# A change to a kernel

A Trainium2 kernel in raw Bass. Each change is traced through the code before it is run; then its result is given, and at the end why.

## The inputs

From the reference program:

~~~python
kernel_name = 'mk_flamingo_gated_d4_seqx_r8_5b54b5'
~~~

The reference program's inputs, by name, type and shape:

~~~text
x: float32 [32, 128, 128]
ctx_2048: float32 [32, 128, 256]
itok_Bx1_68_817: int32 [32, 1]
mask_BxS2_ik0: int32 [32, 128]
mask_BxS2_if0: int32 [32, 128]
g_xattn: float32 [4]
g_ffn: float32 [4]
L0_xattn_b: float32 [128]
L0_ffn_w1_w: float32 [512, 128]
L0_ffn_w1_s: float32 [512]
L0_ffn_w2_w: float32 [512, 128]
L0_ffn_w2_s: float32 [512]
L0_ffn_h1_w: float32 [512, 512]
L0_ffn_h1_s: float32 [512]
L0_ffn_h2_w: float32 [512, 512]
L0_ffn_h2_s: float32 [512]
L0_ffn_w3_w: float32 [128, 512]
L0_ffn_w3_s: float32 [128]
L1_xattn_w_qkv: float32 [384, 128]
L1_xattn_w_proj: float32 [128, 128]
L1_xattn_b_proj: float32 [128]
L1_ffn_g1: float32 [128]
L1_ffn_g2: float32 [128]
L1_ffn_w_down: float32 [128, 64]
L1_ffn_wq: float32 [64, 64]
L1_ffn_wk: float32 [64, 64]
L1_ffn_wv: float32 [64, 64]
L1_ffn_w_up: float32 [64, 128]
L1_ffn_router_w: float32 [128, 8]
L1_ffn_w1: float32 [8, 128, 256]
L1_ffn_w2: float32 [8, 256, 128]
L1_ffn_w3: float32 [8, 128, 256]
L2_xattn_b: float32 [1]
L2_ffn_gamma: float32 [128]
L2_ffn_beta: float32 [128]
L2_ffn_Wg: float32 [8, 128]
L2_ffn_bg: float32 [8]
L2_ffn_W1: float32 [8, 512, 128]
L2_ffn_b1: float32 [8, 512]
L2_ffn_W2: float32 [8, 128, 512]
L2_ffn_b2: float32 [8, 128]
L3_xattn_W_in: float32 [128, 128]
L3_xattn_b_in: float32 [128]
L3_xattn_g_res: float32 [128]
L3_xattn_g_init: float32 [256]
L3_ffn_w_gate: float32 [512, 128]
L3_ffn_w_up: float32 [512, 128]
L3_ffn_w_down: float32 [128, 512]
~~~

## The kernel

This version passes the check below. Parts that the changes do not touch are left out, as marked.

~~~python
from contextlib import ExitStack
import numpy as np
import concourse.bass as bass
from concourse import mybir
F32 = mybir.dt.float32
BF16 = mybir.dt.bfloat16
I32 = mybir.dt.int32
U32 = mybir.dt.uint32
F32R = mybir.dt.float32r
ALU = mybir.AluOpType
ACT = mybir.ActivationFunctionType
AX = mybir.AxisListType
B, S, D = 32, 128, 128
NP = B // 2
NG = B // 4
# ... lines 16 to 18 left out
BLK = 256
# ... lines 20 to 22 left out
NBLK = FULL + 8
# ... lines 24 to 72 left out
LANDING = {"xs": 2800, "x": 20000, "cst": 8000, "v": 6800, "cx": 5000, "moe": 9000, "k8": 5000, "q8": 5000, "ks": 5000, "scatter": 3500, "gy": 3500, "zero": 60000}
def reckon(s):
    k = s.kind
    A = s.get("A")
    f = {
# ... lines 78 to 86 left out
        "scores": lambda: (("pe", 230 + (220 if A.bias_i is not None or A.causal else 0)), ("dve", 720)),
        "max_parts": lambda: (("dve", 1050),),
        "max_rows": lambda: (("pe", 130), ("act", 290), ("sp", 1800)),
        "weights": lambda: (("pe", 230 + (220 if A.causal else 0)), ("act", 640 if A.bias_i is None else 720)),
        "sums": lambda: (("pe", 560 * len(s.blocks)),),
# ... lines 92 to 101 left out
        "vs_ones": lambda: (("pool", 6000 if s.q is None else 1550),),
# ... lines 103 to 159 left out
class Plan:
    def __init__(self):
# ... lines 162 to 167 left out
        self.by = {}
# ... lines 169 to 171 left out
        self.end = 0
# ... lines 173 to 186 left out
    def do(self, kind, **fields):
        s = Step(kind=kind, **fields)
        self.steps.append(s)
        chain = reckon(s)
# ... lines 191 to 193 left out
        if chain[0][0] != "pe":
            need += [u.full for u in uses if u.full and u.full not in self.fresh]
        t = self.ready(need)
        for e, ns in chain:
            times[e] = self.clock[e] = t = max(self.clock[e], t + 100) + ns
        self.first, self.end = chain[0][0], t
        outs = [*self.fresh, *([s.done] if "done" in s else []), *[u.drained for u in uses if u.by in times]]
        for c in outs:
            if c:
                self.at[c] = self.landing(c[0]) + t if c[0].startswith("dma") else times.get(self.by.get(c[0]), t) + (150 if self.by.get(c[0]) == "pe" else 0)
# ... lines 204 to 206 left out
    def inc(self, eng, name):
        self.count[name] = self.count.get(name, 0) + 1
        c = self.last[eng] = (name, self.count[name])
        self.by[name] = eng
        self.at[c] = self.end
# ... lines 212 to 214 left out
    def dma(self, name, n=1):
        self.count[name] = self.count.get(name, 0) + 16 * n
        c = (name, self.count[name])
        self.at[c] = self.end + self.landing(name)
        self.fresh.append(c)
        self.made.append(c)
        return c
    def use(self, bank, by, fills=True):
        n = self.turn.get(bank, 0)
        self.turn[bank] = n + 1
        before = (f"free{bank}", n) if n else None
# ... lines 226 to 229 left out
    def now(self):
        return tuple(self.last[n] for n in ("pe", "dve", "act", "pool") if self.last[n])
# ... lines 232 to 236 left out
class Engine:
    def __init__(self, handle, sems, chain):
        self.e = handle
        self.sems = sems
        self.chain = chain
# ... lines 242 to 252 left out
    def step(self, ins):
        ins.then_inc(self.sems[self.chain], 1)
        self.n += 1
        return (self.chain, self.n)
# ... lines 257 to 259 left out
class Memory:
    def __init__(self, nc, ctx, io):
# ... lines 262 to 266 left out
        self.cst = sb("cst", [128, sum(w for _, w in CST.values())])
        self.X = sb("X", [128, B, D])
# ... lines 269 to 274 left out
        self.U = sb("U", [128, B, D])
# ... lines 276 to 289 left out
        self.cols = sb("cols", [128, sum(w for _, w in COLS)])
# ... lines 291 to 357 left out
        def scratch(name, n=128):
            return nc.dram_tensor(name, [NP, 6, n, 256], BF16, kind="Internal").ap()
        self.scratch = {n: scratch(n) for n in ("sc_k", "sc_q0", "sc_q1", "sc_q3", "sc_s")}
        self.scratch |= {n: scratch(n, 64) for n in ("sc_f0", "sc_f1")}
        self.tok_rows = nc.dram_tensor("tok_rows", [SPARE + 8 * BLK, 128], F32, kind="Internal").ap()
        self.y_rows = [[nc.dram_tensor(f"y_rows{i}{h}", [NBLK * BLK, 128], F32, kind="Internal").ap() for h in range(2)] for i in range(2)]
# ... lines 364 to 366 left out
        self.buf = [[self.block_buffers(self.CF, 2048, self.CF[:, 5120:6144], 512), self.block_buffers(self.KF, 0, self.KF[:, 3072:4096], 512)],
                    [self.block_buffers(self.CF, 0, HBF[:, 0:2048], 1024)] * 2]
        self.buf[0][0].work, self.buf[0][1].work = self.CF[:, 5120:6144], self.KF[:, 3072:4096]
        self.buf[1][0].work = HBF[:, 3072:4096]
# ... lines 371 to 382 left out
        self.xf3 = [F[:, o:o + 512] for F, o, *_ in lanes]
        self.hT = [F[:, o + 512:o + 1024] for F, o, *_ in lanes]
        self.qn = [a[:, 0:256].bitcast(BF16) for a in self.hT]
        self.qT = [a[:, 256:512].bitcast(BF16) for a in self.hT]
        self.H = [[F[:, o + 512 * j:o + 512 * j + 512] for j in range(4)] for _, _, F, o, _, _ in lanes]
        self.q2 = [F[:, o:o + 1024].bitcast(BF16).rearrange("p (k w) -> p k w", k=4) for _, _, _, _, F, o in lanes]
# ... lines 389 to 394 left out
    def block_buffers(self, F, o, h, n):
        at_ = lambda first, w, k: [F[:, o + first + w * i:o + first + w * i + w] for i in range(k)]
        return Step(wc=at_(0, 512, 2), xs=at_(1024, 256, 3), xT=at_(1792, 256, 2), ys=at_(2304, 256, 3), h=[h[:, n * i:n * i + n] for i in range(2)])
# ... lines 398 to 407 left out
class Attention:
    def __init__(self, name, H, dh, vd, ctx_kb, self_kb, gi, bias_i=None, causal=False, base=0):
        self.name, self.H, self.dh, self.vd, self.gi = name, H, dh, vd, gi
        self.ctx, self.own, self.bias_i, self.causal, self.base = ctx_kb, self_kb, bias_i, causal, base
        self.R = 48 // H
        self.slots, self.side, self.every = 8, 2, 2
# ... lines 414 to 418 left out
    def at(self, p):
        return (p + self.base) % self.R
def make_plan():
    P = Plan()
    do, inc, dma, use, now = P.do, P.inc, P.dma, P.use, P.now
    side = []
# ... lines 425 to 429 left out
    def soon(fn, need=(), rank=2, tag=None, unit=None):
        at_ = next((i for i, x in enumerate(side) if x.rank > rank), len(side))
        side.insert(at_, Step(fn=fn, need=need, rank=rank, tag=tag, unit=(unit or fn).__qualname__))
    def run(x):
        side.remove(x)
# ... lines 435 to 438 left out
    def flush(tag):
        while any(x.tag == tag for x in side):
            run(next(x for x in side if x.tag == tag))
# ... lines 442 to 451 left out
    def run_side(n, rank=3):
        for k in range(n):
            x = next((x for x in side if x.rank <= rank and can(x)), None)
            if x is None:
# ... lines 456 to 458 left out
    def drain(done):
        while not done():
            if not run_side(1):
                t = min(max(P.ready(x.need() if callable(x.need) else x.need), P.clock["pe"] + 50) for x in side)
                P.idle(t)
# ... lines 464 to 472 left out
    def misc():
# ... lines 474 to 476 left out
    def chain(fns, rank=2, tag=None):
        def part(i):
            return fns[i] if isinstance(fns[i], tuple) else (fns[i], None)
        def go(i):
            P.made = []
            if part(i)[0]() is False:
                soon(lambda: go(i), later(), rank, tag)
            elif i + 1 < len(fns):
                fn, need = part(i + 1)
                soon(lambda: go(i + 1), tuple(P.made) if need is None else need, rank, tag, fn)
            else:
                fns.append(None)
        soon(lambda: go(0), part(0)[1] or (), rank, tag, part(0)[0])
    def add(line, fns, rank=2):
        if not line or line[-1] is None:
            line[:] = fns
            chain(line, rank)
# ... lines 494 to 514 left out
    def xs(b0, n):
# ... lines 516 to 518 left out
    def k_load(p):
        do("k_load", p=p, free=sp_free[p % 2])
        k_raw[p] = dma(f"dma_k{p % 2}")
    cut = (0, 4, 16, 32)
    def x_load(i):
        do("x_load", i=i, lo=cut[i], hi=cut[i + 1])
        t = dma(f"dma_x{i}")
# ... lines 526 to 530 left out
    t_cst = dma("dma_cst")
    k_load(1)
    do("ints_load")
    t_i = dma("dma_ints", 3)
# ... lines 535 to 537 left out
    t_g = dma("dma_g", 2)
    t_cols = dma("dma_cols")
    t_row1 = dma("dma_row1")
    t_w = {}
    def load_weights():
        do("weights_load")
        t_w["big"] = dma("dma_big", len(BIG))
        t_w["small"] = dma("dma_small", len(SMALL))
# ... lines 546 to 554 left out
    do("setup", cst=t_cst, ints=t_i, g=t_g, cols=t_cols, uses=biasu)
# ... lines 556 to 564 left out
    def norm_out(s, dst, free=None, done="normed", second=None, by="dve"):
        t = inc(by, f"{done}_{by}")
# ... lines 567 to 570 left out
    def transposed(k, n, need, free, scale=None, who=None):
        u = use(misc(), "act")
# ... lines 573 to 576 left out
    def split_in(src, need, which=0):
# ... lines 578 to 583 left out
    def store(parts, dests, p):
        c, t = parts
        n = sum(3 for _ in dests)
        comp_free[c] = dma(f"dma_comp{c}", n)
        do("parts_store", comp=c, need=t, dests=dests, p=p)
        return comp_free[c]
    def load_rows(A, tile, name, sc, p, need):
        n = 2 if A.dh == 16 else 1
        do("rows_load", A=A, tile=tile, name=name, sc=sc, p=p, need=need)
        return dma(f"dma_{name}{A.at(p)}", n)
    def load_v(p):
        k = p % 3
        do("v_load", p=p, k=k, free=vr_free[k])
        return dma(f"dma_v{k}")
# ... lines 598 to 608 left out
    def attention(A, prep, finish, may=lambda p, what: True, hold={}):
        H, n_s, n_st, lag = A.H, A.n_s, A.n_st, A.lag
        prepped, ready_m, wait_pv, got, coming = {}, {}, [], {}, {}
# ... lines 612 to 625 left out
        def m_turn(b, t):
            p, k = b // 2, b % 4
            u = use(misc(), "act")
            do("max_rows", A=A, b=b, k=k, need=t, use=u, free=mT_free[k], rows=prepped[p]["qk"], const=t_const)
            mcb_free[k] = u.full
            mT_free[k] = ready_m[b] = dma(f"dma_m{k}", 3)
        def st_unit(b, i):
# ... lines 633 to 641 left out
            if b2 == 1 and i == n_st - 1:
# ... lines 643 to 646 left out
                if A.own:
                    ks_free[A.at(p)] = u.full
            return (b, G, kb, slot, u.drained)
        def pv_unit(unit):
# ... lines 651 to 658 left out
            blocks = got.pop((b, G))
# ... lines 660 to 663 left out
            ts = [inc("pe", "summed") for _ in blocks]
            do("sums", A=A, b=b, G=G, blocks=[x[:2] for x in blocks], exps=tuple(x[2] for x in blocks), v=tuple(prepped[p]["v"]),
               free=pv_use[b].before if G == 0 else None)
            for (_, s, _), t in zip(blocks, ts):
                pt_free[s] = t
            if G == H // 4 - 1:
                if b2 == 1:
# ... lines 671 to 673 left out
                    if A.own:
# ... lines 675 to 677 left out
        def pv_turn(b, te):
            k = b % 2
            flush(("o", b - 1))
            u = use(misc(), "dve")
# ... lines 682 to 716 left out
        def loaded(p):
            if p - 1 in coming:
                loaded(p - 1)
# ... lines 720 to 725 left out
        def begin():
# ... lines 727 to 729 left out
        def go(hook=lambda t: None):
            drain(lambda: all(p in prepped for p in ahead))
# ... lines 732 to 734 left out
            for tstep in range(B + lag):
                hook(tstep)
                tasks = []
                if tstep < B:
# ... lines 739 to 741 left out
                order = sorted(((i + 0.5) / len(g), gi, f) for gi, g in enumerate(tasks) for i, f in enumerate(g))
# ... lines 743 to 746 left out
                for _, _, f in order:
                    r = f()
                    if r is not None:
# ... lines 750 to 753 left out
                    run_side(A.side, 2)
# ... lines 755 to 757 left out
                for pp in range(NP):
                    if load_step[pp] == tstep:
                        loaded(pp)
# ... lines 761 to 763 left out
            for b in (B - 2, B - 1):
                while any(x.tag == ("o", b) for x in side):
                    fill(next(x.need for x in side if x.tag == ("o", b)))
                    run(next(x for x in side if x.tag == ("o", b)))
        return begin, go, st_done, pv_done
    def prep_ctx(A, sc, first, given=lambda p: None):
        def prep(p):
            k = p % 2
            got = {}
            def n1():
                given(p)
                got["s"] = norm_in(("X", 2 * p), 2, xs(2 * p, 2), by="act")
            def n2():
# ... lines 777 to 790 left out
            return [n1, n2, *([lambda: k_split(p)] if first else []), qT, parts, keep, loads]
# ... lines 792 to 798 left out
    def finish_mm(n, wname, end):
        def finish(b, k, t):
            def turn():
                u = use(misc(), "act")
                do("o_turn", n=n, k=k, need=t, use=u, free=oT_free[k])
                rec_free[k] = u.full
                def mul():
                    u2 = use(misc(), "dve")
                    do("o_project", n=n, k=k, weight=wname, need=(u.drained, t_w["small"]), use=u2)
                    oT_free[k] = u2.full
                    end(b, k, u2)
# ... lines 810 to 814 left out
    AF = Attention("af", 16, 4, 4, 0, 1, None, causal=True, base=1)
    A2 = Attention("a2", 8, 16, 16, 1, 0, 2, bias_i=1)
    soon(load_weights, (), 1)
    begin0, run0, *_ = attention(A0, prep_ctx(A0, "sc_q0", True), finish_add(0))
# ... lines 819 to 826 left out
    def prep_x1(p):
        k = p % 2
        got = {}
        def n1():
            got["s"] = norm_in(("X", 2 * p), 2, xs(2 * p, 2), by="act")
        def n2():
            got["n"] = norm_out(got["s"], ("xn", k), xn_free[k], by="act")
        def n3():
            got["T"] = transposed(k, 2, got["n"], xT_free[k])
        def qk():
            ta = inc("act", "x1_q")
            u = use(misc(), "act")
# ... lines 839 to 847 left out
        def vv():
            u = use(misc(), "act")
# ... lines 850 to 858 left out
        return [n1, n2, n3, qk, parts, vv, keep, keep2, loads]
# ... lines 860 to 868 left out
    def ffn0():
        start_w = [tuple(pt_free), ()]
        now0 = now()
# ... lines 872 to 879 left out
        def n_(g):
            s = norm_in(("X", 4 * g), 4, (xs(4 * g, 4), fr["nf"]))
# ... lines 882 to 920 left out
        def add(g):
            u = use(bank(), "dve")
            do("f0_add", g=g, use=u, need=yt[g], x=xs(4 * g, 4))
# ... lines 924 to 934 left out
        for g in range(NG):
            if g + 2 < NG:
                n_(g + 2)
            if g + 1 < NG:
# ... lines 939 to 944 left out
            if g + 2 < NG:
                t_(g + 2)
            if g + 1 < NG:
                mix1(g + 1)
            down(g)
        add(NG - 1)
        end = now()
        pt_free[:] = [end] * 8
        q8_free[2], k8_free[2], ks_free[2] = inc("pool", "clear_pool"), inc("pool", "clear_pool"), inc("pool", "clear_pool")
        do("slot2_clear", need=end)
    t_zero = dma("dma_zero", 17)
    ffn0()
    pe_after_ffn0 = P.last["pe"]
    def prep_f1(p):
        k = p % 2
        got = {}
        def n1():
            got["s"] = norm_in(("X", 2 * p), 2, xs(2 * p, 2), twice="second")
        def n2():
# ... lines 964 to 966 left out
        def n3():
            got["n"] = norm_out(got["s"], ("xn", k), xn_free[k], second=(("U", 2 * p), got["u"]), by="act")
        def n4():
            got["T"] = transposed(k, 2, got["n"], xT_free[k], scale="g1")
        def cc():
            u = use(misc(), "act")
# ... lines 973 to 975 left out
        def qk():
            u = use(misc(), "dve")
# ... lines 978 to 983 left out
        def vv():
# ... lines 985 to 987 left out
            u = use(misc(), "act")
# ... lines 989 to 991 left out
        def loads():
            need = ks_free[AF.at(p)]
            if p < 3:
                do("ks_zero", A=AF, p=p, need=need)
                dma(f"dma_ks{AF.at(p)}")
# ... lines 997 to 999 left out
        return [n1, n2, n3, n4, cc, qk, parts, vv, keep, loads]
    def experts_of(i, **fields):
        return Step(i=i, placed=0, scatters=[0, 0], scattered=[None] * 2, sorted=[None] * 2, xf_free=[None] * 2, t_free=[None] * 2, stored=[None] * 2, loaded=[None] * 2, done=[None] * 2, **fields)
    E1 = experts_of(0, gi=5, chunks=2, xf=(("HB", 6), ("HB", 7)), t=(0, 1), weight="router_w", scale="g2", bcol=None, plus=None)
    E2 = experts_of(1, gi=6, chunks=4, xf=(("AT", 0), ("sp32", 0)), t=(2, 3), weight="WgT", scale="gamma", bcol="beta", plus=1e-8)
    def sorted_front(E, g):
        got, b0, k, h = {}, 4 * g, g % 2, g // 4
        def n0():
            got["s"] = norm_in(("X", b0), 4, xs(b0, 4), twice="second", by="act")
        def n1():
# ... lines 1010 to 1015 left out
        def n2():
            got["n"] = norm_out(got["s"], E.xf[k], (E.xf_free[k], E.begin), second=(("U", b0), got["u"]) if E.i else None, by="act")
        def n3():
            u = use(misc(), "act")
            do("gate_turn", g=g, xf=E.xf[k], t=E.t[k], use=u, need=got["n"], scale=E.scale, bcol=E.bcol, free=(E.t_free[k], E.begin))
            got["T"], got["turned"] = u.drained, u.full
        def n4():
            u = use(misc(), "dve")
# ... lines 1024 to 1026 left out
        def n5():
# ... lines 1028 to 1030 left out
        def n6():
# ... lines 1032 to 1035 left out
        def n8():
            u = use(misc(), "dve")
# ... lines 1038 to 1040 left out
        def base():
            d = inc("dve", "x")
            do("x_base", g=g, gi=E.gi, need=(xs(b0, 4), us(b0, 4), t_tg), done=d)
            for j in range(4):
                x_done[b0 + j] = d
        def n9(j):
            do("scatter", g=g, i=E.i, xf=E.xf[k], j=j, need=(got["n"], got["p"], t_zero, E1.loaded[h] if E.i else None))
            E.scattered[k] = dma(f"dma_scatter{k}", 2)
            if j < 3:
                return
            E.xf_free[k] = E.scattered[k], got["turned"]
            E.scatters[h] += 1
# ... lines 1053 to 1059 stand in the diff
        c = Step()
        def table():
            c.tab, c.idx = inc("dve", "block_table"), inc("dve", "y_index")
            do("block_table", i=E.i, h=h, need=(E.sorted[h], start), done=c.tab)
            do("y_index", i=E.i, h=h, done=c.idx)
        def load(j):
            if j < NBLK:
                do("block_load", i=E.i, h=h, j=j, need=(c.tab, E.sorted[h], start), free=t_full.get(j - 3))
                loaded[j] = dma(f"dma_xs{j % 3}")
        def loads():
            load(0)
            load(1)
        def first(n):
            if n:
                load(n + 1)
            if n < NBLK:
                u = use(bank(), "act")
                do("block_turn", i=E.i, h=h, j=n, use=u, need=(loaded[n], start), free=up_full.get(n - 2))
                t_full[n], turned[n] = u.full, u.drained
                w_ready[n] = inc("act", "block_w")
                do("block_weights", i=E.i, h=h, j=n, need=(c.tab, t_w), free=up_full.get(n - 2), done=w_ready[n])
        def second(n):
# ... lines 1082 to 1086 left out
                do("block_up", i=E.i, h=h, j=j, ua=ua, ub=ub, need=(turned[j], w_ready[j]), tanh=t, h_free=(down_full.get(j - 2), c.idx))
                up_full[j] = ub.full
                h_done[j] = ub.drained
                if E.i == 0:
                    do("block_gate", i=E.i, h=h, j=j, ua=ua, ub=ub, tanh=t)
            if 0 <= n - 2 < NBLK:
                j = n - 2
                u = use(bank(), "act" if E.i == 0 else "dve")
                do("block_down", i=E.i, h=h, j=j, use=u, need=(h_done[j], t_w), free=stored.get(j - 3), bias=t_2.get("b2"))
                down_full[j] = u.full
                do("block_store", i=E.i, h=h, j=j, need=u.drained)
                stored[j] = dma(f"dma_ys{j % 3}")
            if n == NBLK + 1:
                E.stored[h] = (c.idx, *(stored[NBLK - 1 - i] for i in range(3)))
                E.loaded[h] = tuple(loaded[NBLK - 1 - i] for i in range(3))
                E.done[h] = (*E.stored[h], down_full[NBLK - 1])
        return [(table, lambda: E.sorted[h]), loads, *[u for n in range(NBLK + 2) for u in (
            (lambda n=n: first(n), lambda n=n: loaded.get(n, ())),
            (lambda n=n: second(n), lambda n=n: (turned.get(n - 1, ()), w_ready.get(n - 1, ()), h_done.get(n - 2, ()))))]]
    fronts = [[], []]
    gy_free = [[None] * 8, [None] * 16]
    def gy_at(i, b):
        return b - 16 if i and b >= 16 else b % 8
    def fetch(E, b, free):
        k = gy_at(E.i, b)
        do("fetch", i=E.i, b=b, k=k, need=E.stored[b // 16], free=(free, gy_free[E.i][k]))
        return dma(f"dma_gy{E.i}{k}", 2)
# ... lines 1114 to 1118 left out
    def end_f1(b, k, u):
        do("f1_end", b=b, k=k, use=u, need=u_done[b])
        u_done[b] = u.drained
        if b % 4 == 3:
            add(fronts[b // 4 % 2], sorted_front(E1, b // 4))
    may = lambda p, what: 13 + p in st_x1 if what == "loads" else what != "vv" or 12 + p in pv_x1
    AF.slots = 6
    begin_f1, run_f1, *_ = attention(AF, prep_f1, finish_mm(64, "w_up", end_f1), may=may)
    run_x1(lambda t: begin_f1() if t == 28 else None)
    t_2 = {}
    do("moe1_load", need=pe_after_ffn0)
    t_m = dma("dma_moe1", 2)
    E1.begin = now()
# ... lines 1132 to 1144 stand in the diff
            add(fronts[b // 4 % 2], sorted_front(E2, b // 4))
# ... lines 1146 to 1152 stand in the diff
            return None
        if E1.stored[b // 16] is None or b - 8 >= added1[0]:
            return False
        got1[b] = fetch(E1, b, after_f1)
        return None
    def add1(b):
        if b < added1[0]:
            return None
        if b not in got1:
            return False
        combine(E1, b, got1[b])
        added1[0] += 1
        return None
    def given2(p):
        for b in range(added1[0], 2 * p + 2):
            fetch1(b)
            add1(b)
    do("moe2_small_load")
    t_2["bg"] = dma("dma_bg")
    do("k8_ones", need=E1.done[0])
    k8_ones = inc("act", "clear_act"), inc("pool", "clear_pool")
    q8_free[:] = [after_f1] * 6
# ... lines 1175 to 1183 stand in the diff
            drain(lambda: E1.stored[1] is not None)
# ... lines 1185 to 1195 stand in the diff
        def lane(k, w):
            free.update({f"{n}{k}": w for n in ("hT", "xf", "qn", "sil0", "sil1", "sc")})
            free.update({(n, k, j): w for n in ("h", "q2") for j in range(4)})
        lane(0, w)
        lane(1, w)
        def w0():
            do("q_load", need=w)
            tok["w"] = dma("dma_q", 3)
            tok["row0"] = dma("dma_bin")
            tok["row1"] = dma("dma_ginit")
            tok["const"] = inc("dve", "q_const")
        def m0():
            u = use(misc(), "dve")
# ... lines 1209 to 1215 left out
        def w2():
            u = use(misc(), "dve")
# ... lines 1218 to 1224 left out
        setup = [w0, m0, w1, w2, lambda: w3(0), lambda: w3(1), lambda: w3(2)]
        def context(g):
            got, c = {}, g % 2
            def c0():
                do("cx_load", g=g, c=c, free=free["cx", c])
                got["c"] = dma(f"dma_cx{c}")
            def c1():
                got["e"] = inc("dve", "ends")
                do("ends", g=g, c=c, need=(tok["bidx"], free["eb", c]), done=got["e"])
            def c2():
                u = use(misc(), "dve")
                do("end_marks", g=g, c=c, use=u, need=(got["e"], tok["const"]))
                free["eb", c] = u.full
                got["bm"] = u.drained
            def c3():
                got["s"] = norm_in(("CX", c), 4, got["c"], rms=True, by="act")
            def c4():
                u = use(misc(), "dve")
                got["gm"] = inc("dve", "picks")
                do("picks", g=g, c=c, use=u, need=got["bm"], free=free["gm", c], done=got["gm"])
            def c5():
                t = norm_out(got["s"], ("UP", c), free["up", c], by="act")
                free["cx", c] = t
                got["u"] = inc("dve", "up_scaled")
                do("up_scale", c=c, need=(t, tok["row1"]), done=got["u"])
            def c6():
                u = use(misc(), "act")
                do("depool", c=c, use=u, need=got["u"], free=free["dd", c])
                free["up", c] = u.full
                got["d"] = u.drained
            def c7():
                u = use(misc(), "dve")
                do("pick_rows", g=g, c=c, use=u, need=(got["gm"], got["d"]), free=tok["row0"])
                free["dd", c] = free["gm", c] = u.full
                tok["r", g] = u.drained
            return [c0, c1, c2, c3, c4, c5, c6, c7]
        def own(g):
# ... lines 1262 to 1265 left out
            def x0():
                got["s"] = norm_in(("X", b0), 4, xs(b0, 4), twice="both", by="act")
            def x1():
                got["x"] = norm_out(got["s"], ("xf3", k), free[f("xf")], by="act")
            def x3():
                u = use(misc(), "act")
                do("x3_turn", k=k, use=u, need=got["x"], free=free[f("hT")])
                free[f("xf")], got["h"] = u.full, u.drained
            def x4():
                if ("r", g) not in tok:
                    return False
                u = use(misc(), "dve")
                d = inc("dve", "x")
                do("x3_add", g=g, k=k, use=u, need=(got["h"], t_w["small"]), r=tok["r", g], x=(xs(b0, 4), t_tg), done=d)
# ... lines 1280 to 1282 left out
            def f0():
                got["s"] = norm_in(("X", b0), 4, xs(b0, 4), by="act")
            def f1():
# ... lines 1286 to 1294 left out
            def f3():
                u = use(misc(), "act")
                do("quant_turn", k=k, use=u, need=got["q"], free=None)
                got["qT"] = u.drained
            def up(j):
                sl = f(f"sil{j % 2}")
                ua, ub = use(misc(), "act" if silu else "dve"), use(misc(), "dve")
# ... lines 1302 to 1315 left out
            def turn(j):
                u = use(misc(), "act")
                do("h_turn", k=k, j=j, use=u, need=got["q2", j])
                free["q2", k, j], got["T", j] = u.full, u.drained
            def down(j):
                u = use(misc(), "dve")
# ... lines 1322 to 1325 left out
                if j == 3:
                    free[f("sc")] = u.drained
                    do("out_store", g=g, need=(u.drained, xs(b0, 4)))
                    dma("dma_out")
            def step(f, j):
                return lambda: f(j)
            units = [x0, x1, x3, x4, f0, f1, f2, f3, *[(step(up, j), lambda: got["qT"]) for j in range(4)], (scales, lambda: got["m"]),
                     *[(step(quant, j), lambda: got["qs"]) for j in range(4)]]
            for what, j in ((turn, 0), (turn, 1), (down, 0), (turn, 2), (down, 1), (turn, 3), (down, 2), (down, 3)):
# ... lines 1335 to 1341 stand in the diff
        k = gy_at(1, b)
        if any(gy_at(1, c) == k and c not in added2 for c in range(b)):
            return False
        got2[b] = fetch(E2, b, after_a2)
        return None
    def add2(b):
        if b not in got2:
            return False
        combine(E2, b, got2[b])
# ... lines 1351 to 1356 stand in the diff
            lane(3, E2.done[1])
        chain([(lambda b=b: fetch2(b), ()) for b in range(16 * h, 16 * h + 16)], 1 + h)
# ... lines 1359 to 1368 stand in the diff
    return P
def view(m, what):
    name, i, *rest = what if isinstance(what, tuple) else (what, 0)
    n = rest[0] if rest else 512
    if name in ("WBr", "CFr", "KFr", "QFr"):
        return {"WBr": m.WBr, "CFr": m.CFr, "KFr": m.KFr, "QFr": m.QFr}[name][:, i:i + n]
    if name in ("WB", "CF", "KF", "QF"):
        return {"WB": m.WB, "CF": m.CF, "KF": m.KF, "QF": m.QF}[name][:, i:i + n]
# ... lines 1377 to 1404 left out
def tensor_program(pe, plan, m):
# ... lines 1406 to 1414 left out
    def turn(u, src, n, need, ident, out=None):
        pe.wait_ge(need, u.before)
        o = PSB[u.bank] if out is None else out
# ... lines 1418 to 1420 left out
    def setup(s):
# ... lines 1422 to 1430 left out
    def scores(s):
        A, p, b2 = s.A, s.b // 2, s.b % 2
        tiles = [m.K8] * A.ctx + [m.KS] * A.own
        out = PSB[s.use.bank]
        extra = A.bias_i is not None or A.causal
# ... lines 1436 to 1444 left out
        if A.bias_i is not None:
# ... lines 1446 to 1454 left out
    def weights(s):
        A, p, b2 = s.A, s.b // 2, s.b % 2
        tile = ([m.K8] * A.ctx + [m.KS] * A.own)[s.kb]
# ... lines 1458 to 1467 left out
    def sums(s):
        A, p, b2 = s.A, s.b // 2, s.b % 2
        vts = [m.VA] * A.ctx + [m.VS] * A.own
        pe.wait_ge(s.exps, s.v, s.free)
        for kb, slot in s.blocks:
# ... lines 1473 to 1556 left out
    def block_turn(s):
        turn(s.use, m.buf[s.i][s.h].xs[s.j % 3], 2, s.need, C("ident"))
    def block_up(s):
        B_ = m.buf[s.i][s.h]
# ... lines 1561 to 1567 left out
    def block_down(s):
        o, h = PSB[s.use.bank], m.buf[s.i][s.h].h[s.j % 2]
        _, w, n = m.experts[s.i]
# ... lines 1571 to 1627 left out
    run_program(plan, dict(
        setup=setup, transpose_x=transpose_x, scores=scores, max_rows=max_rows, weights=weights, sums=sums, sums_turn=sums_turn, x1_qk=x1_qk,
# ... lines 1630 to 1633 left out
def run_program(plan, units):
    for s in plan.steps:
        part = units.get(s.kind)
        if part is not None:
# ... lines 1638 to 1655 left out
def vector_program(v, plan, m, cu):
    PSB, C, col, tg = m.PSB, m.C, m.col, m.tg
    e = v.e
    def setup(s):
# ... lines 1660 to 1763 left out
        v.done(e.scalar_tensor_tensor(out=m.X[:, s.b, :], in0=m.otmp[:, s.k, :], scalar=tg[:, s.gi:s.gi + 1], in1=m.X[:, s.b, :],
                                      op0=ALU.mult, op1=ALU.add), s.done)
# ... lines 1766 to 1770 left out
        v.done(e.scalar_tensor_tensor(out=m.X[:, s.b, :], in0=a, scalar=tg[:, 1:2], in1=m.X[:, s.b, :], op0=ALU.mult, op1=ALU.add), s.done)
# ... lines 1772 to 1781 left out
        v.done(e.scalar_tensor_tensor(out=m.space[s.k][:, s.m, :], in0=PSB[s.ub.bank], scalar=col("w2_s", s.m), in1=m.AT[:, s.a, :],
                                      op0=ALU.mult, op1=ALU.mult), s.ub.drained)
# ... lines 1784 to 1800 left out
    def gate_logits(s):
        L, V, E, ix = m.LG[:, s.g % 2, :, 0:8], m.LG[:, s.g % 2, :, 8:16], m.EG[:, s.g % 2], m.ix[:, s.g % 2]
        P3 = PSB[s.use.bank][:, 0:32].rearrange("p (b e) -> p b e", b=4)
        v.wait_ge(s.use.full, s.free, s.plus)
        if s.plus is None:
# ... lines 1806 to 1816 left out
    def gate_pick(s):
        bs = slice(4 * s.g, 4 * s.g + 4)
        E, ix, s0, s1 = m.EG[:, s.g % 2], m.ix[:, s.g % 2], m.small[:, 0, bs], m.small[:, 1, bs]
        M, ek = m.pick, m.ek[:, s.i, :, bs]
        v.wait_ge((v.chain, v.n), s.need)
# ... lines 1822 to 1824 left out
        number = C("blocks")[:, 0:8].unsqueeze(1).unsqueeze(1).broadcast_to([128, 2, 4, 8])
# ... lines 1826 to 1847 left out
    def block_table(s):
        work = m.buf[s.i][s.h].work if s.i == 0 else m.buf[1][0].work
# ... lines 1850 to 1855 left out
        j_ = C("blocks")[0:1, :]
# ... lines 1857 to 1859 left out
        v.wait_ge(v.step(e.tensor_scalar(F(0), F(0), 1.0 / BLK, 0.5 - 0.5 / BLK, ALU.mult, ALU.add)))
# ... lines 1861 to 1867 left out
        v.wait_ge(v.step(e.scalar_tensor_tensor(out=F(3), in0=F(1), scalar=-float(BLK), in1=first, op0=ALU.mult, op1=ALU.add)))
# ... lines 1869 to 1874 left out
        v.wait_ge(v.step(e.tensor_scalar(f(7), j_, float(BLK), None, ALU.mult)))
        v.wait_ge(v.step(e.tensor_scalar(f(5), f(5), 1.0 - (SPARE - BLK * FULL), None, ALU.add)))
        v.wait_ge(v.step(e.tensor_scalar(f(6), f(4), 7.5, None, ALU.is_lt)))
        v.wait_ge(v.step(e.tensor_tensor(f(5), f(5), f(6), ALU.mult)))
        v.wait_ge(v.step(e.tensor_scalar(f(5), f(5), float(SPARE - BLK * FULL), None, ALU.add)))
# ... lines 1880 to 1884 left out
    def y_index(s):
        work = m.buf[s.i][s.h].work if s.i == 0 else m.buf[1][0].work
        ek, pi = (a[:, s.i, :, 16 * s.h:16 * s.h + 16] for a in (m.ek, m.pidx))
        at_, wide_ = work[:, 576:608].rearrange("p (k b) -> p k b", k=2), work[:, 608:864].rearrange("p (k b e) -> p k b e", k=2, e=8)
        n8 = lambda a: a.unsqueeze(1).unsqueeze(1).broadcast_to([128, 2, 16, 8])
        v.wait_ge(v.step(e.tensor_copy(at_, pi)))
        v.wait_ge(v.step(e.tensor_tensor(wide_, ek.unsqueeze(3).broadcast_to([128, 2, 16, 8]), n8(C("blocks")[:, 0:8]), ALU.is_equal)))
        v.wait_ge(v.step(e.tensor_tensor(wide_, wide_, n8(work[:, 3 * NBLK:3 * NBLK + 8]), ALU.mult)))
# ... lines 1893 to 1895 left out
    def block_gate(s):
        h = m.buf[s.i][s.h].h[s.j % 2]
# ... lines 1898 to 1901 left out
    def block_down(s):
        if s.i == 0:
            return
        y, o = m.buf[s.i][s.h].ys[s.j % 3], PSB[s.use.bank][:, 0:256]
# ... lines 1906 to 1920 left out
        v.done(e.scalar_tensor_tensor(out=x, in0=u, scalar=tg[:, s.gi:s.gi + 1], in1=x, op0=ALU.mult, op1=ALU.add), s.done)
# ... lines 1922 to 1972 left out
        v.done(e.scalar_tensor_tensor(out=x, in0=m.RR(s.g), scalar=tg[:, 3:4], in1=x, op0=ALU.mult, op1=ALU.add), s.done)
# ... lines 1974 to 2015 left out
        v.done(e.scalar_tensor_tensor(out=x, in0=PSB[s.use.bank][:, 0:128], scalar=m.sc[:, s.k, s.j, 6:7], in1=x, op0=ALU.mult, op1=ALU.add),
               s.use.drained)
    run_program(plan, dict(
        setup=setup, norm_in=norm_in, norm_out=norm_out, split=split, v_copy=v_copy, scores=scores, max_parts=max_parts, sums_clear=sums_clear,
# ... lines 2020 to 2024 left out
def scalar_program(a, plan, m):
    PSB, C, col = m.PSB, m.C, m.col
    act = a.e.activation
    def setup(s):
# ... lines 2029 to 2051 left out
    def transpose_x(s):
        a.wait_ge(s.use.full, s.free, s.cols)
        scale = 1.0 if s.scale is None else col(s.scale) if isinstance(s.scale, str) else s.scale
# ... lines 2055 to 2060 left out
    def weights(s):
# ... lines 2062 to 2064 left out
        if A.bias_i is not None:
# ... lines 2066 to 2103 left out
    def gate_turn(s):
        a.wait_ge(s.use.full, s.free)
        f, bz = (ACT.Copy, 0.0) if s.bcol is None else (ACT.Identity, col(s.bcol))
        a.done(act(m.t_buf[s.t], PSB[s.use.bank].rearrange("p (a b) -> p a b", a=2), f, bias=bz, scale=col(s.scale)), s.use.drained)
    def gate_exp(s):
        E = m.EG[:, s.g % 2]
# ... lines 2110 to 2113 left out
    def block_turn(s):
        x, o = m.buf[s.i][s.h].xT[s.j % 2], PSB[s.use.bank][:, 0:256]
# ... lines 2116 to 2121 left out
    def block_weights(s):
        a.wait_ge(s.need, s.free)
        at_ = table(s, 1, 7 * 512)
        a.done(act(m.buf[s.i][s.h].wc[s.j % 2], m.experts[s.i][0][:, bass.ds(at_, 512)], ACT.Copy, scale=0.5 if s.i == 0 else 1.0), s.done)
    def block_up(s):
        h = m.buf[s.i][s.h].h[s.j % 2]
# ... lines 2128 to 2139 left out
    def block_down(s):
        if s.i == 0:
            a.wait_ge(s.use.full, s.free)
            a.done(act(m.buf[0][s.h].ys[s.j % 3], PSB[s.use.bank][:, 0:256], ACT.Copy, scale=2.0), s.use.drained)
# ... lines 2144 to 2147 left out
    def zero_rows(s):
        zero = m.io["zero"].rearrange("a b -> (a b)")
        for r in range(17):
            rows, n = m.tok_rows[ROWS * r:ROWS * (r + 1) if r < 16 else SPARE + 8 * BLK, :], 9216 if r < 16 else 8192
# ... lines 2152 to 2158 left out
        a.done(act(m.hT[s.k], PSB[s.use.bank], ACT.Copy, scale=col("g_res")), s.use.drained)
# ... lines 2160 to 2165 left out
        a.done(act(m.qn[s.k], m.xf3[s.k], ACT.Identity, bias=m.magic[:, 1:2]), s.done)
# ... lines 2167 to 2179 left out
    run_program(plan, dict(
        setup=setup, norm_out=norm_out, transpose_x=transpose_x, max_rows=max_rows, weights=weights, sums_copy=sums_copy, x1_qk=x1_qk, x1_v=v_out, f1_v=v_out,
# ... lines 2182 to 2184 left out
def pool_program(g, plan, m):
    C, e = m.C, g.e
    before = [None]
    def step(ins):
        before[0] = g.step(ins)
    def done(ins, count):
        before[0] = g.done(ins, count)
# ... lines 2192 to 2203 left out
    def setup(s):
# ... lines 2205 to 2211 left out
    def vs_ones(s):
        g.wait_ge(before[0], s.need)
        done(e.memset(m.VS[:, :, :] if s.q is None else m.VS[:, s.q, :], 1.0), count())
# ... lines 2215 to 2231 left out
    def fetch(s):
        g.wait_ge(s.need, s.free)
        for k in range(2):
            e.indirect_dma_start(m.gy[s.i][s.k][:, 128 * k:128 * k + 128], None, m.y_rows[s.i][s.b // 16],
# ... lines 2236 to 2289 left out
    run_program(plan, dict(setup=setup, ks_clear=ks_clear, vs_ones=vs_ones, va_ones=va_ones, slot2_clear=slot2_clear, k8_ones=k8_ones,
                           norm_in=norm_in, split=split, scatter=scatter, fetch=fetch))
def sync_program(sp, plan, m, out):
    io, S_ = m.io, sp.sems
    def load(name, dst, src):
        sp.e.dma_start(dst, src).then_inc(S_["dma_" + name], 16)
    def k_load(s):
        p = s.p
        sp.wait_ge(s.free)
        load(f"k{p % 2}", m.sp32[:, p % 2, :], io["kT"][:, 256 * p:256 * p + 256])
    def x_load(s):
        load(f"x{s.i}", m.X[:, s.lo:s.hi, :], io["x"][s.lo:s.hi].rearrange("b t d -> t b d"))
    def cst_load(s):
        load("cst", m.cst[:, :], io["cst"])
    def ints_load(s):
        load("ints", m.ints[:, 0, :], io["seq"].rearrange("b a -> a b").broadcast_to([128, 32]))
        load("ints", m.ints[:, 1, :], io["maskT"])
        load("ints", m.ints[:, 2, :], io["lensT"])
    def gates_load(s):
        load("g", m.graw[:, 0:4], io["g_xattn"].rearrange("(a n) -> a n", a=1).broadcast_to([128, 4]))
        load("g", m.graw[:, 4:8], io["g_ffn"].rearrange("(a n) -> a n", a=1).broadcast_to([128, 4]))
        load("cols", m.cols[:, :], io["cols"])
        load("row1", m.rows[:, 1, :], m.row_bc("b_proj"))
    def weights_load(s):
        for name, _ in BIG:
            load("big", m.wb[name], io[name])
        for name, _, _ in SMALL:
            load("small", m.wsm[name], io[name])
    def parts_store(s):
        parts = m.comp[:, s.comp, :].rearrange("p (c t) -> p c t", c=3)
        sp.wait_ge(s.need)
        for kind, lo, n, name in s.dests:
            sc = m.scratch[name]
            for c, (at_, k) in enumerate(((0, 3), (3, 2), (5, 1))):
                src = parts[lo:lo + n, 0:k, :] if kind == "q" else parts[lo:lo + n, c:c + 1, :].broadcast_to([n, k, 256])
                load(f"comp{s.comp}", sc[s.p, at_:at_ + k].rearrange("c p t -> p c t"), src)
    def rows_load(s):
# ... lines 2327 to 2330 left out
        if A.dh == 16:
            for par in range(2):
                src = sc[p].rearrange("c (d h e) t -> (c d) h e t", d=8, e=2)[:, :, par, :]
                load(name, dst[48 * par:48 * par + 48, :].rearrange("r (h t) -> r h t", h=8), src)
        else:
            load(name, dst[0:6 * A.dh, :], sc[p].rearrange("c (d h) t -> (c d) (h t)", d=A.dh))
    def ks_zero(s):
        sp.wait_ge(s.need)
        load(f"ks{s.A.at(s.p)}", m.place(m.KS, s.A.at(s.p), 16)[24:48, :].bitcast(F32), io["zero"])
    def v_load(s):
        p = s.p
        sp.wait_ge(s.free)
        load(f"v{s.k}", m.vraw[:, s.k, :].rearrange("p (b d) -> p b d", b=2), io["ctx_2048"][2 * p:2 * p + 2, :, 128:256].rearrange("b t d -> t b d"))
    def max_rows(s):
        A, H = s.A, s.A.H
        o = 128 * (s.b % 2)
        dst = m.place(m.Q8, A.at(s.b // 2), H)[96:99, :].rearrange("c (h t) -> c h t", h=H)[:, :, o:o + 128]
        sp.wait_ge(s.use.drained, s.rows)
        for c in range(3):
            load(f"m{s.k}", dst[c:c + 1], m.mT[c * H:c * H + H, s.k, :])
    def moe1_load(s):
        sp.wait_ge(s.need)
        load("moe1", m.WB[:, 0:4096], io["m13"])
        load("moe1", m.WB[:, 4096:6144], io["m2"])
    def block_load(s):
        sp.wait_ge(s.need, s.free)
        at_ = sp.e.value_load(m.tab[0:1, s.h, 0, s.j:s.j + 1], min_val=0, max_val=SPARE + 7 * BLK)
        load(f"xs{s.j % 3}", m.buf[s.i][s.h].xs[s.j % 3].rearrange("p (i d) -> p i d", i=2),
             m.tok_rows[bass.ds(at_, BLK), :].rearrange("(p i) d -> p i d", i=2))
    def block_store(s):
        sp.wait_ge(s.need)
        o = BLK * s.j
        load(f"ys{s.j % 3}", m.y_rows[s.i][s.h][o:o + BLK, :].rearrange("(p i) d -> p i d", i=2), m.buf[s.i][s.h].ys[s.j % 3].rearrange("p (i d) -> p i d", i=2))
    def moe2_small_load(s):
        load("bg", m.rows2[:, :], io["bg"].rearrange("(a n) -> a n", a=1).broadcast_to([128, 8]))
    def moe2_load(s):
        sp.wait_ge(s.need)
        load("moe2", m.KF[:, 0:4096], io["W1T"])
        load("moe2", m.WB[:, 0:4096], io["W2T"])
    def b2_load(s):
        sp.wait_ge(s.need)
        load("b2", m.b2bc, io["b2"].rearrange("e d -> (e d)").unsqueeze(0).broadcast_to([128, 1024]))
    def q_load(s):
        sp.wait_ge(s.need)
        for i, name in enumerate(("qg", "qu", "qd")):
            load("q", m.W3[:, i, :], io[name])
        load("bin", m.rows[:, 0, :], m.row_bc("b_in"))
        load("ginit", m.rows[:, 1, :], m.row_bc("g_init"))
    def cx_load(s):
        sp.wait_ge(s.free)
        load(f"cx{s.c}", m.CX[s.c], io["ctx_2048"][4 * s.g:4 * s.g + 4].rearrange("b t d -> t b d"))
    def out_store(s):
        sp.wait_ge(s.need)
        load("out", out[4 * s.g:4 * s.g + 4].rearrange("b t d -> t b d"), m.X[:, 4 * s.g:4 * s.g + 4, :])
    def out_wait(s):
        sp.wait_ge(("dma_out", 16 * NG))
# ... lines 2387 to 2404 left out
def layout(inputs):
# ... lines 2406 to 2412 left out
    a["kT"] = c(n["ctx_2048"][:, :, :128].transpose(2, 0, 1)[by_place(16, 8)]).reshape(128, B * S)
# ... lines 2414 to 2445 left out
    a["cols"] = c(np.concatenate([a.pop(name) for name, _ in COLS], axis=1))
    return a
def kernel(**inputs):
# ... lines 2449 to 2454 left out
    out = nc.dram_tensor("out", (B, S, D), F32, kind="ExternalOutput").ap()
# ... lines 2456 to 2458 left out
~~~

## The check

Each version is built for the chip and then run in the instruction-level simulator with its race detector on. The run must end, and the outputs must be finite and agree with the reference within bounds. A version can fail by a data race, a semaphore race, a deadlock, NaN or inf, wrong values, a read of memory that it has not written, or a refusal by the build. The simulator fills memory that was never written with NaN and refuses most reads of bytes that still belong to an earlier tile. The race detector takes semaphore waits and drains, with what follows from them, as order. Queue order serves between TensorE's matmuls and transposes, except in the row-tile case below; on another engine it does not order a compute instruction's write after an earlier compute instruction's read, whatever the distance. It also counts as data races, when nothing orders them, two engines on one PSUM bank and 32-partition quadrant, reads included; two matmuls from different row tiles of one tiling mode into one bank and quadrant; and two Pool instructions in which different Q7 cores both read or both write the same 16 partitions, the cores being counted from each operand's start partition. A wait on an engine's compute instruction covers its earlier compute instructions. Most reads of SBUF or PSUM bytes last written under another tensor's name are refused, padding included.

## Change 1, to the kernel above

~~~diff
--- before.py
+++ after.py
@@ -1053,7 +1053,7 @@
             if E.scatters[h] == 4:
                 E.sorted[h] = tuple(E.scattered), ("placed", P.count["placed"])
                 E.end(h)
-        return [*([n0] if E.i else []), n1, n2, n3, n4, n5, n6, n8, *[(lambda j=j: n9(j), lambda: got["p"]) for j in range(4)], (base, ())]
+        return [*([n0] if E.i else []), n1, n2, n3, n4, n5, n6, n8, (base, ()), *[(lambda j=j: n9(j), lambda: got["p"]) for j in range(4)]]
     def blocks(E, h, t_w, start, bank):
         loaded, turned, w_ready, up_full, stored = {}, {}, {}, {}, {}
         h_done, t_full, down_full = {}, {}, {}
@@ -1132,13 +1132,18 @@
     for q in range(4):
         do("va_ones", q=q, need=va_free[q])
         va_free[q] = inc("pool", "clear_pool")
+    after = {}
+    def second1():
+        if "f1" not in after:
+            return False
+        chain(blocks(E1, 1, t_m, after["f1"], misc), 3)
+        return None
     def end1(h):
-        if h == 0:
-            chain(blocks(E1, 0, t_m, E1.begin, misc), 3)
+        chain([second1] if h else blocks(E1, 0, t_m, E1.begin, misc), 3)
     E1.end = end1
     run_f1()
-    drain(lambda: not side)
-    after_f1 = now()
+    after_f1 = after["f1"] = now()
+    drain(lambda: E1.done[0] and E1.sorted[1])
     def finish2(b, k, t):
         finish_add(2)(b, k, t)
         if b % 4 == 3:
@@ -1146,7 +1151,7 @@
     A2.side, A2.every = 3, 1
     may2 = lambda p, what: what != "n1" or 2 * p + 1 < added1[0]
     begin2, run2, *_ = attention(A2, prep_ctx(A2, "sc_q3", False, lambda p: given2(p)), finish2, may2, {8: 10, 9: 11})
-    E2.begin, E2.end = after_f1, lambda h: None
+    E2.begin, E2.end = after_f1, lambda h: third() if h else None
     got1, added1 = {}, [0]
     def fetch1(b):
         if b in got1:
@@ -1175,9 +1180,8 @@
     k8_free[:] = [after_f1] * 2 + [k8_ones[0]] * 2 + [k8_ones[1]] * 2
     vr_free[:] = [after_f1] * 3
     pt_free[6:8] = E1.xf_free
-    chain(blocks(E1, 1, t_m, after_f1, misc), 3)
     begin2()
-    chain([(lambda b=b: fetch1(b), lambda b=b: E1.stored[b // 16] or ()) for b in range(B)], 1)
+    chain([(lambda b=b: fetch1(b), lambda b=b: E1.stored[b // 16] or ()) for b in range(B)], 2)
     chain([(lambda b=b: add1(b), lambda b=b: got1.get(b, ())) for b in range(B)], 1)
     def more(t):
         if t == 9:
@@ -1185,11 +1189,9 @@
             do("moe2_load", need=E1.done[1])
             t_2["w"] = dma("dma_moe2", 2)
     run2(more)
-    drain(lambda: not side)
     after_a2 = now()
     do("b2_load", need=after_a2)
     t_2["b2"] = dma("dma_b2")
-    L3 = {}
     def layer3(w):
         free = {(n, c): w for n in ("cx", "up", "dd", "gm", "eb") for c in range(2)}
         tok = {}
@@ -1335,7 +1337,13 @@
                 units.append((step(what, j), lambda what=what, j=j: got["q2" if what is turn else "T", j]))
             return units
         return setup, context, own, lane
-    setup, context, own, lane = layer3(after_a2)
+    L3 = {}
+    def third():
+        L3["units"] = setup, context, *_ = layer3((now(), E2.xf_free))
+        def contexts():
+            for c in range(2):
+                chain([f for g in range(c, NG, 2) for f in context(g)], 1)
+        chain([*setup, contexts], 1)
     ring[1] = misc_turn[1] = 8
     got2, added2 = {}, set()
     def fetch2(b):
@@ -1351,6 +1359,9 @@
         added2.add(b)
         return None
     def half(h):
+        if "units" not in L3:
+            return False
+        _, _, own, lane = L3["units"]
         if h:
             gy_free[1][8:] = [E2.done[1]] * 8
             lane(2, E2.done[1])
@@ -1359,10 +1370,7 @@
         lanes = [[], []] if h == 0 else [[], [], [], []]
         for g in range(4 * h, 4 * h + 4):
             add(lanes[g % len(lanes)], [*[(lambda b=b: add2(b), lambda b=b: got2.get(b, ())) for b in range(4 * g, 4 * g + 4)], *own(g)], 1)
-    def contexts():
-        for c in range(2):
-            chain([f for g in range(c, NG, 2) for f in context(g)], 1)
-    chain([*setup, contexts], 1)
+        return None
     chain([*blocks(E2, 0, t_2["w"], after_a2, bank), lambda: half(0), *blocks(E2, 1, t_2["w"], after_a2, bank), lambda: half(1)])
     drain(lambda: not side)
     do("out_wait")
~~~

### Trace

1. The hunks, in order.
 - `sorted_front`: `(base, ())` moves ahead of the four `n9` units. It touches X, U and the counter `x`.
 - `end1`: half 1 of the E1 blocks now starts from `second1`, which returns False until `after["f1"]` exists. `after_f1 = now()` is taken before the drain, and the drain waits only for `E1.done[0] and E1.sorted[1]`.
 - `E2.end` calls `third()` for h = 1.
 - The later `chain(blocks(E1, 1, ...))` goes, and the `fetch1` chain gets rank 2.
 - The `drain(lambda: not side)` after `run2` goes, and `L3` moves.
 - `third()` builds layer 3 with `w = (now(), E2.xf_free)`: W3, rows 0 and 1, CX, UP, and the lanes.
 - `half` returns False without units and takes `own, lane` from `L3`. The old top-level setup chain goes.

2. Can `base` now write X while ACT still reads it? `x_base` runs on DVE with `need=(xs(b0, 4), us(b0, 4), t_tg)`, without `got["n"]`. Earlier on the same DVE stream, `gate_logits` does `v.wait_ge(s.use.full, ...)`. That PE count follows the drained `gate_turn`. The PE turn behind `gate_turn` has `need=got["n"]`, which follows the ACT norm. DVE has therefore already waited past the read of X. The scatter reads `E.xf[k]` rather than X, so putting it after `base` loses nothing.

3. Why does the move matter? `E.sorted[1]` is set inside `n9(3)` at the fourth scatter group of the half. Lines `fronts[0]` and `fronts[1]` carry g = 4, 6 and g = 5, 7. When the count reaches 4, all four `base` units have been emitted and `x_done[16..31]` are set. With `base` last, g = 7 could still have owed its `base` at that moment, and `xs` would have been stale for `combine`. The new order suits a drain that stops at `E1.sorted[1]`.

4. `end1` by hand. At g = 3, h = 0: blocks 0 are chained with `E1.begin`, as before. At g = 7, h = 1: `chain([second1], 3)`. If that comes during `run_f1`, `go(0)` gets False and queues itself again through `soon(lambda: go(i), later(), ...)`. After `after_f1 = after["f1"] = now()` it succeeds and chains blocks 1, whose table need is `E.sorted[1]`, already a tuple. `E1.done` starts as `[None] * 2`, so the drain condition is false until `n == NBLK + 1` fills `E.done[0]`. The side list cannot run empty first, since those chains are what completes the condition.

5. `after_f1` is now earlier. Which uses leaned on the full drain?
 - `k8_ones` has `need=E1.done[0]`, and `k8_free[2:]` takes its results, so the CF buffers of E1 half 0 stay guarded by name.
 - `pt_free[6:8] = E1.xf_free` guards HB 6 and 7 by both the scatter and the PE turn.
 - `fetch1` needs `E1.stored[b // 16]` besides `after_f1`.
 - `E2.begin`, `vr_free`, `q8_free` and `k8_free[0:2]` cover AT, sp32, vraw, Q8 and K8 0-1. The E1 fronts that run late name HB 6/7 and t 0/1, and the E1 half-0 block buffers come from CF 2048 up.
 - Whether `t_buf` 0/1 or the gather buffers alias any of these is in left-out lines; no printed line shows an overlap.

6. Half 1 of E1 on KF against `moe2_load`. The load writes KF 0:4096 and WB 0:4096 with `need=E1.done[1]`, after `drain(lambda: E1.stored[1] is not None)` at t = 9. `stored` and `done` are set by the same unit, so the need is never None. The drain can finish because `second1` no longer returns False after `run_f1`.

7. The ranks. `may2` holds `n1` of p = 0 until `added1[0] > 1`. `fetch1(0)` has `E1.stored[0]` from the drain and `0 - 8 < 0`, so it runs, and `add1(0)` follows. Rank 2 only delays fetches behind rank-1 work, and `run_side(A.side, 2)` still admits it. There is no stall here.

8. The removed drain after `run2`. Removed with it: `after_a2` no longer covers the remaining E2 fronts, certainly g = 7. Those use AT, sp32 and t 2/3. E2 blocks begin with `start = after_a2` on CF 0 and HBF, which A2's own instructions have left; `after_a2` covers A2's compute. Half 0's table also needs `E2.sorted[0]`. For half 1, `half(0)` sits between the two block lists and returns False until `L3["units"]` exists, that is, until `E2.sorted[1]`. A table call with None as its need is therefore impossible.

9. Can E2 half-0 block loads race with E2 half-1 scatters on `tok_rows`? The starting kernel already let E1 half-0 loads overlap the g = 4..7 scatters, since `end1(0)` chained the blocks at once; the rows come from data, with index lines left out. For the reuse between experts, the scatter still names `E1.loaded[h]`.

10. `third()` by hand. It runs in `n9(3)` of the last front to finish. `now()` then includes the last PE, DVE, ACT and Pool counts, so A2, all gate work and all `base` writes are included. DMA reads are not in `now()`; the scatter reads of AT and sp32 are, through `E2.xf_free`, whose entries hold `(E.scattered[k], got["turned"])`. `E.xf_free[k]` is assigned before `E.scatters[h] += 1`, so both entries are current. Does `now()` pull in E2 block work and close a cycle? Every such count belongs to an already emitted instruction, so the waits point backwards only.

11. Python order. `third` is defined after `run2`, while `E2.end` may name it earlier. The last front is added from `finish2` at b = 31, at the tail of `run2`, with a chain of more than ten units and several latencies still ahead. The printed tail only flushes tags `("o", 30)` and `("o", 31)`, with `fill` in between, so reaching `n9(3)` there is unlikely, though `fill` is left out. `L3["units"] = setup, context, *_ = layer3(...)` stores the whole four-tuple, which `half` unpacks.

12. A form question: `E2.xf_free` is a list inside the tuple `w`. Flattening of needs is left out, so acceptance of a list is not visible; the same list's elements elsewhere are passed as tuples. It is not evidence of a fault.

13. PSUM. `ring[1] = misc_turn[1] = 8` now precedes the last E2 front units, so they rotate over the larger ring. Each still takes `use(misc(), ...)`, whose `before` is `(f"free{bank}", n)`, so an earlier drain is waited for per bank.

14. Weighing. No certain fault appears on the printed lines. The riskiest new access is layer 3's lane writes over AT while E2's last scatters may still read it; `layer3((now(), E2.xf_free))` closes it. The remaining doubt is aliasing under the earlier `after_f1` and `after_a2`, which would show as a data race. The forecast is a pass.

Verdict before the run: it passes the check (chance of passing: 70 in 100).

### Result

The version failed with a semaphore race.

~~~text
SemaphoreRace: SP (I-1701) increments semaphore 179:dma_xs1 from 128 to 144 and is not ordered after PE (I-14738)'s wait for it >= 128, which can be met by SP (I-1651) (incremented it to 128) and also by this update: on hardware the wait may pass after either.
~~~

## Trying a fix

SP's I-1701 raises dma_xs1 from 128 to 144; PE's I-14738 waits for at least 128, which SP's I-1651 reaches. Both halves of E1 load through `dma_xs{j % 3}`. If NBLK is 24, which left-out lines likely give, one half adds 8 times 16, so 128 is half 0's last xs1 load and 144 is half 1's `load(1)`. Its `free` is empty, and `start` is now the `now()` taken before the drain. `second1` asks only for `after["f1"]`, so half 1 can even be emitted among half 0's blocks. Formerly the full drain preceded `now()`. This repair puts half 1 after half 0 in the plan and at run time. `E1.done[0]` supplies both: its `down_full` follows PE's turns, and its `stored` counts order the shared `dma_ys` counters too. E2's halves already run in one chain, with DVE drains ahead of the second table.

~~~diff
--- before.py
+++ after.py
@@ -1135,7 +1135,7 @@
     after = {}
     def second1():
-        if "f1" not in after:
+        if "f1" not in after or E1.done[0] is None:
             return False
-        chain(blocks(E1, 1, t_m, after["f1"], misc), 3)
+        chain(blocks(E1, 1, t_m, (*after["f1"], *E1.done[0]), misc), 3)
         return None
     def end1(h):
~~~

Half 1's first loads wait for half 0's last PE product and last stores, so each dma_xs and dma_ys increment follows the ones already counted. The waits name only instructions emitted earlier, and the drain still ends because half 0's chain fills `E1.done[0]` by itself. What may remain is a second fault behind this one: buffers or counters that the removed full drains guarded, in left-out lines, or a late `third()`. A pass is somewhat likelier than not. Chance of passing: 66 in 100.

The patched version read memory that it had not written, or went out of bounds.

~~~text
RuntimeError: Attempt to read data for sbuf tensor pidx (id: 69) accessed memory that's partially uninitialized
~~~

### A second try, on top of the first

The semaphore race is gone, and a fault that it hid or that the shifted order brings out now shows. Of the printed reads of `pidx`, `y_index` fits: it takes sixteen columns of a half, `m.pidx[:, s.i, :, 16 * s.h:16 * s.h + 16]`. E1's tables are chained from `E1.end` once `E1.sorted[h]` is set, and E2's second table stands behind `half(0)`. E2's first table has no such guard. The change cut the full drain after `run2`, so a front of g = 0 to 3 can still be queued then. `E2.sorted[0]` is likely None there, and an empty need, which `scatter` also passes, likely counts as ready. The table and `y_index` are then emitted before `place` has filled the half. A first unit that returns False until `E2.sorted[0]` exists supplies the order and restores no drain.

~~~diff
--- before.py
+++ after.py
@@ -1372,5 +1372,5 @@
             add(lanes[g % len(lanes)], [*[(lambda b=b: add2(b), lambda b=b: got2.get(b, ())) for b in range(4 * g, 4 * g + 4)], *own(g)], 1)
         return None
-    chain([*blocks(E2, 0, t_2["w"], after_a2, bank), lambda: half(0), *blocks(E2, 1, t_2["w"], after_a2, bank), lambda: half(1)])
+    chain([lambda: None if E2.sorted[0] else False, *blocks(E2, 0, t_2["w"], after_a2, bank), lambda: half(0), *blocks(E2, 1, t_2["w"], after_a2, bank), lambda: half(1)])
     drain(lambda: not side)
     do("out_wait")
~~~

E2's first table now comes after all four fronts of its half, and its need names their scatters and the placed count. The guard is retried as `second1` is, and the fronts do not depend on the E2 blocks, so no stall is expected. Risks are a different reader of `pidx`, and aliasing or shared counters between late fronts, E2 blocks and the early layer 3 that the removed drain kept apart. The odds are about even. Chance of passing: 57 in 100.

The patched version passed the check.

The run confirms that both patches together pass, though the patched version was not run on a chip. It does not prove which instruction read `pidx`: that `y_index` did, that `place` fills it and that an empty need counts as ready are guesses at left-out lines. That the counts 128 and 144 belong to half 0's last load and half 1's `load(1)` rests on an NBLK of 24, whose value is in a left-out line, and on half 0's loads all being emitted first; if the halves were emitted interleaved, the numbers would name other loads, but the shared semaphore and the missing order would be the same fault. The guard cures the second fault. The first patch cures the race with more order than needed, giving up overlap between E1's halves.

## Why change 1 failed

The first rule comes from the message: an increment that a wait did not count, but that can also meet it, must be ordered after that wait, or after the increments that it counted. In the starting kernel `drain(lambda: not side)` came before `after_f1 = now()`, so half 1's `start` held half 0's last PE count. The Trainium skill's DMA page confirms the harm: with two DMAs in flight on one semaphore, the later one's early increments can fill the count before the earlier has landed, so PE could turn stale rows.

The second rule is one of the plan: a need is read when its step is emitted, so a table emitted while `E.sorted[h]` is None carries no wait for the fronts. The full drain after `run2` had protected E2's first table. That this was the unwritten read of `pidx` is likely, and the run that passed with the guard bears it out. A chip run was not made.

The trace in hindsight. Step 4 stopped short: its claim that `second1` succeeds and chains blocks 1 checked only that the need is a tuple. It never asked whether blocks 0 was still running, although the new drain condition names `E1.done[0]` precisely because it may be unset. Step 5 listed users of the earlier `after_f1` but omitted `start` of half 1. No step read `loaded[j] = dma(f"dma_xs{j % 3}")`, whose name lacks `h`, beside `free=t_full.get(j - 3)`.

Step 8 also leaned too far. It took `E2.sorted[0]` as a wait of half 0's table, which holds only if the value is set when the unit is emitted, and it called a table call with None impossible, having looked at half 1 alone. Step 14's doubt about aliasing looked at memory and left out semaphores and unset needs, and its forecast of a pass was wrong.

To carry over. When a removed drain or an earlier `now()` lets two instances of one pipeline overlap, list every semaphore name they share. Check that each instance's first increments are ordered after the other's last waits on that name, or after the increments that those waits counted, since per-instance `free` entries are empty at the start. Check too that each need taken from a shared record is set when its step is emitted, since the drain may have been what set it.
